# Four-layer residual convolution stack on eight images: group norm, split-fp16 banded matmuls, halo fetches by DMA, and hand-placed semaphores on all five queues

A Trainium2 kernel in raw Bass, reviewed for correctness before it was run.

## The reference

~~~python
import numpy as np
import jax
import jax.numpy as jnp
def _softmax(x, axis=-1):
    return jax.nn.softmax(x, axis=axis)
def _gelu(x):
    return jax.nn.gelu(x, approximate=True)
def _silu(x):
    return jax.nn.silu(x)
def _sigmoid(x):
    return jax.nn.sigmoid(x)
def _layernorm(x, axis=-1, eps=1e-5):
    m = jnp.mean(x, axis=axis, keepdims=True)
    v = jnp.var(x, axis=axis, keepdims=True)
    return (x - m) / jnp.sqrt(v + eps)
def _scatter_add(tgt, idx, src, axis=0):
    return tgt.at[idx].add(src)
def _segment_sum(src, seg, n):
    return jax.ops.segment_sum(src, seg, n)
kernel_name = 'mk_conv_preact_d4_conv_nchw16_39d9e1'
def setup_inputs(seed: int = 0):
    np.random.seed(seed)
    _w = jnp.asarray
    def _rec_inputs():
        import jax
        import jax.numpy as jnp
        _gk = jax.random.key(seed)
        x = -7.109e-05 + 0.9999 * jax.random.normal(jax.random.fold_in(_gk, 1), (8, 16, 512, 512), jnp.float32)
        return x
    x = _rec_inputs()
    def _L0_conv_setup():
        import jax, jax.numpy as jnp
        import numpy as np
        B, C_IN, H, W = (16, 16, 512, 512)
        C_OUT, KH, KW = (16, 3, 3)
        N_EXPERTS = 3
        key = jax.random.key(seed)
        k1, k2, k3, k4 = jax.random.split(key, 4)
        x = jax.random.normal(k1, (B, C_IN, H, W), dtype=jnp.float32)
        fan_in = C_IN * KH * KW
        bound = np.sqrt(6.0 / fan_in)
        w_experts = jax.random.uniform(k2, (N_EXPERTS, C_OUT, C_IN, KH, KW), minval=-bound, maxval=bound, dtype=jnp.float32)
        bias = jnp.zeros((C_OUT,), dtype=jnp.float32)
        fc_bound = 1.0 / np.sqrt(C_IN)
        fc_w = jax.random.uniform(k3, (N_EXPERTS, C_IN), minval=-fc_bound, maxval=fc_bound, dtype=jnp.float32)
        fc_b = jnp.zeros((N_EXPERTS,), dtype=jnp.float32)
        return {'x': x, 'w_experts': w_experts, 'bias': bias, 'fc_w': fc_w, 'fc_b': fc_b}
    _L0_conv_all = _L0_conv_setup()
    _L0_conv_in = {k: v for k, v in _L0_conv_all.items() if k in ('w_experts', 'bias', 'fc_w', 'fc_b', )}
    del _L0_conv_all
    def _L1_conv_setup():
        import jax, jax.numpy as jnp
        import numpy as np
        K_SIZE = 3
        PAD = K_SIZE // 2
        def _diag_L(n, k):
            half = k // 2
            d = np.zeros(n, dtype=np.float32)
            d[:half] = 1.0
            d[n - half:] = 1.0
            if 2 * half < k:
                d[half] = 1.0
            return d
        def _circular_pad(w, H, W, k, p):
            w = jnp.roll(jnp.pad(jnp.flip(w, -1), ((0, 0), (0, 0), (0, 0), (0, W - k))), -p, axis=-1)
            w = jnp.roll(jnp.pad(jnp.flip(w, -2), ((0, 0), (0, 0), (0, H - k), (0, 0))), -p, axis=-2)
            return w
        key = jax.random.key(seed)
        kx, kw = jax.random.split(key)
        x = jax.random.normal(kx, (16, 16, 256, 256), dtype=jnp.float32)
        weight = jax.random.normal(kw, (16, 16, 3, 3), dtype=jnp.float32) * (2.0 / (16 * 9)) ** 0.5
        return {'x': x, 'weight': weight}
    _L1_conv_all = _L1_conv_setup()
    _L1_conv_in = {k: v for k, v in _L1_conv_all.items() if k in ('weight', )}
    del _L1_conv_all
    def _L2_conv_setup():
        import jax, jax.numpy as jnp
        import numpy as np
        K_SIZE = 3
        PAD = K_SIZE // 2
        def _diag_L(n, k):
            half = k // 2
            d = np.zeros(n, dtype=np.float32)
            d[:half] = 1.0
            d[n - half:] = 1.0
            if 2 * half < k:
                d[half] = 1.0
            return d
        def _circular_pad(w, H, W, k, p):
            w = jnp.roll(jnp.pad(jnp.flip(w, -1), ((0, 0), (0, 0), (0, 0), (0, W - k))), -p, axis=-1)
            w = jnp.roll(jnp.pad(jnp.flip(w, -2), ((0, 0), (0, 0), (0, H - k), (0, 0))), -p, axis=-2)
            return w
        key = jax.random.key(seed)
        kx, kw = jax.random.split(key)
        x = jax.random.normal(kx, (16, 16, 256, 256), dtype=jnp.float32)
        weight = jax.random.normal(kw, (16, 16, 3, 3), dtype=jnp.float32) * (2.0 / (16 * 9)) ** 0.5
        return {'x': x, 'weight': weight}
    _L2_conv_all = _L2_conv_setup()
    _L2_conv_in = {k: v for k, v in _L2_conv_all.items() if k in ('weight', )}
    del _L2_conv_all
    def _L3_conv_setup():
        import jax, jax.numpy as jnp
        import numpy as np
        KERNEL = 5
        PADDING = 2
        key = jax.random.key(seed)
        k1, k2 = jax.random.split(key)
        x = jax.random.normal(k1, (16, 16, 512, 512), dtype=jnp.float32)
        filter_w = jax.random.normal(k2, (16, 16, KERNEL), dtype=jnp.float32)
        return {'x': x, 'filter_w': filter_w}
    _L3_conv_all = _L3_conv_setup()
    _L3_conv_in = {k: v for k, v in _L3_conv_all.items() if k in ('filter_w', )}
    del _L3_conv_all
    return {
        "x": x,
        "L0_conv_w_experts": _L0_conv_in["w_experts"],
        "L0_conv_bias": _L0_conv_in["bias"],
        "L0_conv_fc_w": _L0_conv_in["fc_w"],
        "L0_conv_fc_b": _L0_conv_in["fc_b"],
        "L1_conv_weight": _L1_conv_in["weight"],
        "L2_conv_weight": _L2_conv_in["weight"],
        "L3_conv_filter_w": _L3_conv_in["filter_w"],
    }
def reference(x, L0_conv_w_experts, L0_conv_bias, L0_conv_fc_w, L0_conv_fc_b, L1_conv_weight, L2_conv_weight, L3_conv_filter_w):
    import jax
    import jax.numpy as jnp
    def _L0_conv_ref(x, w_experts, bias, fc_w, fc_b):
        import jax, jax.numpy as jnp
        import numpy as np
        B, C_IN, H, W = (16, 16, 512, 512)
        C_OUT, KH, KW = (16, 3, 3)
        N_EXPERTS = 3
        pooled = x.mean(axis=(2, 3))
        routing = jax.nn.softmax(pooled @ fc_w.T + fc_b, axis=1)
        kernels = jnp.einsum('bn,noihw->boihw', routing, w_experts)
        xp = jnp.pad(x, ((0, 0), (0, 0), (1, 1), (1, 1)), mode='reflect')
        def conv_one(xi, ki):
            return jax.lax.conv_general_dilated(xi[None], ki, window_strides=(1, 1), padding='VALID', dimension_numbers=('NCHW', 'OIHW', 'NCHW'))[0]
        out = jax.vmap(conv_one)(xp, kernels)
        return out + bias[None, :, None, None]
    def _L1_conv_ref(x, weight):
        import jax, jax.numpy as jnp
        import numpy as np
        K_SIZE = 3
        PAD = K_SIZE // 2
        def _diag_L(n, k):
            half = k // 2
            d = np.zeros(n, dtype=np.float32)
            d[:half] = 1.0
            d[n - half:] = 1.0
            if 2 * half < k:
                d[half] = 1.0
            return d
        def _circular_pad(w, H, W, k, p):
            w = jnp.roll(jnp.pad(jnp.flip(w, -1), ((0, 0), (0, 0), (0, 0), (0, W - k))), -p, axis=-1)
            w = jnp.roll(jnp.pad(jnp.flip(w, -2), ((0, 0), (0, 0), (0, H - k), (0, 0))), -p, axis=-2)
            return w
        B, Ci, H, W = x.shape
        k, p = (K_SIZE, PAD)
        w_pad = _circular_pad(weight, H, W, k, p)
        dL = jnp.asarray(np.outer(_diag_L(H, k), _diag_L(W, k)))
        Lw = jnp.fft.fft2(w_pad * dL)
        Kx = jnp.fft.ifft2(x, norm='ortho')
        z = jnp.einsum('oihw,bihw->bohw', Lw, Kx)
        y = jnp.fft.fft2(z, norm='ortho')
        return jnp.real(y).astype(x.dtype)
    def _L2_conv_ref(x, weight):
        import jax, jax.numpy as jnp
        import numpy as np
        K_SIZE = 3
        PAD = K_SIZE // 2
        def _diag_L(n, k):
            half = k // 2
            d = np.zeros(n, dtype=np.float32)
            d[:half] = 1.0
            d[n - half:] = 1.0
            if 2 * half < k:
                d[half] = 1.0
            return d
        def _circular_pad(w, H, W, k, p):
            w = jnp.roll(jnp.pad(jnp.flip(w, -1), ((0, 0), (0, 0), (0, 0), (0, W - k))), -p, axis=-1)
            w = jnp.roll(jnp.pad(jnp.flip(w, -2), ((0, 0), (0, 0), (0, H - k), (0, 0))), -p, axis=-2)
            return w
        B, Ci, H, W = x.shape
        k, p = (K_SIZE, PAD)
        w_pad = _circular_pad(weight, H, W, k, p)
        dL = jnp.asarray(np.outer(_diag_L(H, k), _diag_L(W, k)))
        Lw = jnp.fft.fft2(w_pad * dL)
        Kx = jnp.fft.ifft2(x, norm='ortho')
        z = jnp.einsum('oihw,bihw->bohw', Lw, Kx)
        y = jnp.fft.fft2(z, norm='ortho')
        return jnp.real(y).astype(x.dtype)
    def _L3_conv_ref(x, filter_w):
        import jax, jax.numpy as jnp
        import numpy as np
        KERNEL = 5
        PADDING = 2
        k = filter_w.shape[-1]
        kernel = filter_w[..., :, None] * jnp.eye(k, dtype=filter_w.dtype)
        out = jax.lax.conv_general_dilated(x, kernel, window_strides=(1, 1), padding=((PADDING, PADDING), (PADDING, PADDING)), dimension_numbers=('NCHW', 'OIHW', 'NCHW'))
        return out
    def _gn(v, G=8, eps=1e-5):
        B_, C_, H_, W_ = v.shape
        g = v.reshape(B_, G, C_ // G, H_, W_)
        m = jnp.mean(g, axis=(2, 3, 4), keepdims=True)
        s = jnp.var(g, axis=(2, 3, 4), keepdims=True)
        return ((g - m) / jnp.sqrt(s + eps)).reshape(v.shape)
    def _ln_c(v, eps=1e-6):
        m = jnp.mean(v, axis=1, keepdims=True)
        s = jnp.var(v, axis=1, keepdims=True)
        return (v - m) / jnp.sqrt(s + eps)
    def _ln_t(v, eps=1e-5):
        m = jnp.mean(v, axis=-1, keepdims=True)
        s = jnp.var(v, axis=-1, keepdims=True)
        return (v - m) / jnp.sqrt(s + eps)
    def _to_tokens(v):
        B_, C_, H_, W_ = v.shape
        return v.reshape(B_, C_, H_ * W_).transpose(0, 2, 1)
    def _from_tokens(t, like):
        B_, C_, H_, W_ = like.shape
        return t.transpose(0, 2, 1).reshape(B_, C_, H_, W_)
    x = x + _L0_conv_ref(_gn(x), L0_conv_w_experts, L0_conv_bias, L0_conv_fc_w, L0_conv_fc_b)
    x = x + _L1_conv_ref(_gn(x), L1_conv_weight)
    x = x + _L2_conv_ref(_gn(x), L2_conv_weight)
    x = x + _L3_conv_ref(_gn(x), L3_conv_filter_w)
    return x
_drawn_inputs = setup_inputs
def setup_inputs(seed=0):
    import zlib
    import numpy as np
    out = dict(_drawn_inputs(seed))
    spreads = {'L0_conv_bias': (0.0, 0.285), 'L0_conv_fc_b': (0.0, 0.307)}
    factors = {'L0_conv_fc_w': 198.039}
    for name, (base, spread) in spreads.items():
        noise = np.random.default_rng([zlib.crc32(name.encode()), seed]).standard_normal(out[name].shape)
        drawn = base * np.exp(spread * noise) if base else spread * noise
        out[name] = jnp.asarray(drawn.astype(out[name].dtype))
    for name, factor in factors.items():
        out[name] = (out[name] * factor).astype(out[name].dtype)
    return out
~~~

## The kernel

A first version; none has passed the check yet.

The kernel keeps one whole image in SBUF, eight rows by sixteen channels on the partitions, and runs all four pre-norm residual convolutions on it before it is stored and the next image is loaded behind it. Each layer normalises 32-row units into a four-slot ring as fp16 high and low parts. It convolves them with banded weight matrices on the tensor engine and adds the rows that cross block borders through small halo matmuls. The row order keeps rows 0 and 7 together and rotates with the block; in layers 0 to 2 the rows that need a halo fill one 32-partition quadrant. Layer 0 mixes its expert kernels on chip from the routing softmax.

~~~python
import concourse.bass as bass
from concourse import mybir
from contextlib import ExitStack
N_IMG, C, H, W = 8, 16, 512, 512
P = 128
ROWS = P // C
BLOCKS = 4
UNITS = H // (ROWS * BLOCKS)
Q = 32
LAYERS = 4
PAD = 2
WP = W + 2 * PAD
SLOTS = 4
HALF = BLOCKS // 2
TAPS = [3, 3, 3, 5]
EXPERTS = 3
GROUP_EPS = 1e-5
SPLIT_SCALE = 64.0
ROW_ORDER = [0, 7, 1, 6, 2, 3, 4, 5]
SQUARE_PIECES = [(-1, -1), (8, -1), (-1, 0), (8, 0), (-1, 1), (8, 1)]
DIAGONAL_PIECES = [(-2, -2), (-1, -1), (8, 1), (9, 2), (-1, -2), (8, 2)]
def row_partition(row, rho):
    at = ROW_ORDER.index(row)
    return Q * ((at // 2 + rho) % 4) + C * (at % 2)
def build(nc, x, experts, bands, consts, small, out):
    fp32, fp16 = mybir.dt.float32, mybir.dt.float16
    ALU, ACT, AX = mybir.AluOpType, mybir.ActivationFunctionType, mybir.AxisListType
    NT = [t * P for t in TAPS]
    E_COLS = NT[0] + Q
    HALVES = [32, 33, 33, 32]
    HALVES_IMG = sum(HALVES)
    BAND_COLS = [BLOCKS * NT[1] + Q, BLOCKS * NT[2] + Q, BLOCKS * NT[3] + 2 * Q]
    DMA = 16
    ctx = ExitStack()
    with ctx:
        def sb(name, shape, dt):
            return ctx.enter_context(nc.sbuf_tensor(name, shape, dt))
        def sem(name):
            return ctx.enter_context(nc.semaphore(name))
        image = sb("image", [P, UNITS, BLOCKS, W], fp32)
        split = sb("split", [P, SLOTS, BLOCKS, 2, WP], fp16)
        halo = sb("halo", [P, 2, BLOCKS, 2, WP], fp16)
        normed = sb("normed", [P, 2, HALF, W], fp32)
        wrap = sb("wrap", [P, 2, WP], fp16)
        main_w = [sb(f"main_w{l}", [P, 2, BLOCKS, TAPS[l], P], fp16) for l in range(LAYERS)]
        halo_w = [sb(f"halo_w{l}", [P, 2, 1 + (l == 3), Q], fp16) for l in range(LAYERS)]
        stats = sb("stats", [P, UNITS, BLOCKS, 6], fp32)
        group_avg = sb("group_avg", [P, P], fp32)
        turns = sb("turns", [P, 3, P], fp32)
        ones = sb("ones", [P, P], fp32)
        tiny = sb("tiny", [P, 2 * EXPERTS + 1], fp32)
        agg = sb("agg", [P, 2], fp32)
        mean = sb("mean", [P, 1], fp32)
        dev = sb("dev", [P, 1], fp32)
        var_p = sb("var_p", [P, 1], fp32)
        var_eps = sb("var_eps", [P, 1], fp32)
        minus_half = sb("minus_half", [P, 1], fp32)
        root = sb("root", [P, 1], fp32)
        newton = sb("newton", [P, 2], fp32)
        scale = sb("scale", [P, 1], fp32)
        shift = sb("shift", [P, 1], fp32)
        zed = sb("zed", [P, EXPERTS], fp32)
        logits = sb("logits", [P, EXPERTS], fp32)
        top = sb("top", [P, 2], fp32)
        expd = sb("expd", [P, EXPERTS], fp32)
        total = sb("total", [P, 2], fp32)
        routing = sb("routing", [P, EXPERTS], fp32)
        psum = ctx.enter_context(nc.psum_tensor("psum", [P, 2, BLOCKS, W], fp32))
        fc_w, fc_b, bias = tiny[:, 0:EXPERTS], tiny[:, EXPERTS:2 * EXPERTS], tiny[:, 2 * EXPERTS:2 * EXPERTS + 1]
        last_slot = split[:, SLOTS - 1, :, :, :].rearrange("p b s w -> p (b s w)").bitcast(fp32)
        expert_w = last_slot[:, 0:EXPERTS * E_COLS].rearrange("p (e c) -> p e c", e=EXPERTS)
        mixed_w = last_slot[:, EXPERTS * E_COLS:(EXPERTS + 1) * E_COLS]
        mean_ps, var_ps, logit_ps = psum[:, 0, 0, 0:1], psum[:, 0, 1, 0:1], psum[:, 0, 2, 0:EXPERTS]
        stage = image[:, 12:15, :, :].rearrange("p u b w -> p (u b w)")
        x_in = [sem(f"x_in{k}") for k in range(4)]
        x_out = [sem(f"x_out{k}") for k in range(4)]
        halo_in = [sem(f"halo_in{k}") for k in range(4)]
        row0_in = sem("row0_in")
        consts_in = sem("consts_in")
        bands_in = sem("bands_in")
        experts_in = sem("experts_in")
        fixed_high = sem("fixed_high")
        fixed_low = sem("fixed_low")
        filled = sem("filled")
        high_done = sem("high_done")
        low_done = sem("low_done")
        split_done = sem("split_done")
        bias_done = sem("bias_done")
        conv_done = sem("conv_done")
        y_done = sem("y_done")
        stats_done = sem("stats_done")
        agg_done = sem("agg_done")
        mean_done = sem("mean_done")
        var_p_done = sem("var_p_done")
        var_done = sem("var_done")
        var_eps_done = sem("var_eps_done")
        root_done = sem("root_done")
        scalars_done = sem("scalars_done")
        zed_done = sem("zed_done")
        logit_done = sem("logit_done")
        top_done = sem("top_done")
        exp_done = sem("exp_done")
        mixed_done = sem("mixed_done")
        turned_done = sem("turned_done")
        mix_high = sem("mix_high")
        mix_low = sem("mix_low")
        dve_step = sem("dve_step")
        block = ctx.enter_context(nc.Block())
        def unit_no(img, layer, u):
            return img * (LAYERS * UNITS) + (layer * UNITS) + u
        def half_no(img, layer, u, h):
            return img * HALVES_IMG + u * 2 + (sum(HALVES[:layer]) + (HALVES[layer] - 32) + h)
        PIECES = 3 * [SQUARE_PIECES] + [DIAGONAL_PIECES]
        HALO_DMAS = [BLOCKS * len(pieces) for pieces in PIECES]
        def halo_level(img, layer, k, i):
            return img * (DMA * 4 * sum(HALO_DMAS)) + i * (DMA * HALO_DMAS[layer]) + \
                DMA * (4 * sum(HALO_DMAS[:layer]) + HALO_DMAS[layer])
        UNIT_DMAS = BLOCKS * 4
        def rows_of(t, img, i, k, rho, pair):
            first, second = ROW_ORDER[2 * pair], ROW_ORDER[2 * pair + 1]
            v = t[bass.ds(img, 1)].rearrange("o c (i k f r) w -> (o r) c i k f w", k=4, f=BLOCKS, r=ROWS)
            return v[first:second + 1:second - first, :, bass.ds(i, 1), k, rho, :]
        def image_rows(i, k, rho, pair):
            q = Q * ((pair + rho) % 4)
            v = image[:, :, :, :].rearrange("p (i k) b w -> p i k b w", k=4)
            return v[q:q + Q, bass.ds(i, 1), k, rho, :]
        @block.sync
        def _(sp):
            def load_unit(img, i, k):
                for rho in range(BLOCKS):
                    for pair in range(4):
                        sp.dma_start(image_rows(i, k, rho, pair), rows_of(x, img, i, k, rho, pair)).then_inc(x_in[k], DMA)
            def store_unit(img, i, k):
                for rho in range(BLOCKS):
                    for pair in range(4):
                        sp.dma_start(rows_of(out, img, i, k, rho, pair), image_rows(i, k, rho, pair)).then_inc(x_out[k], DMA)
            def row_pair(t, first, col):
                a = t[first:first + C, 0, col:col + W]
                return bass.AP(a.tensor, a.offset, [list(a.ap[0]), [1, WP + W]])
            def neighbour(layer, u, rho, row):
                k, side = u % 4, rho + row // ROWS
                if side < 0 and u == 0:
                    if layer == 0:
                        return split[:, k, 0, :, :], row_partition(-row, 0)
                    return wrap[:, :, :], (row_partition(7, 3) if layer < 3 else Q)
                if side >= BLOCKS and u == UNITS - 1:
                    if layer == 0:
                        return split[:, k, 3, :, :], row_partition(6, 3)
                    return wrap[:, :, :], (row_partition(0, 0) if layer < 3 else Q)
                return split[:, (k + side // BLOCKS) % SLOTS, side % BLOCKS, :, :], row_partition(row % ROWS, side % BLOCKS)
            def fetch_halo(layer, u, k):
                for rho in range(BLOCKS):
                    for n, (row, col) in enumerate(PIECES[layer]):
                        source, first = neighbour(layer, u, rho, row)
                        sp.dma_start(row_pair(halo[:, k % 2, rho, :, :], C * n, 0),
                                     row_pair(source, first, PAD + col)).then_inc(halo_in[k], DMA)
            def halo_step(img, layer, i, k, u):
                if u >= 2:
                    level = sp.to_reg(unit_no(img, layer, i * 4 + k - 1))
                    sp.wait_ge(bands_in, DMA)
                    sp.wait_ge(conv_done, level)
                ahead = half_no(img, layer, i * 4 + k + 1, 1) if u < UNITS - 1 else half_no(img, layer, UNITS, 0)
                level = sp.to_reg(ahead)
                sp.wait_ge(bands_in, DMA)
                sp.wait_ge(split_done, level)
                fetch_halo(layer, u, k)
            def store_step(img, i, k):
                level = sp.to_reg(unit_no(img, 3, i * 4 + k + 1))
                sp.wait_ge(bands_in, DMA)
                sp.wait_ge(y_done, level)
                store_unit(img, i, k)
            def reload_step(img, i, k):
                with sp.If(img < N_IMG - 1):
                    level = sp.to_reg(img * (4 * UNIT_DMAS * DMA) + (i * (UNIT_DMAS * DMA) + UNIT_DMAS * DMA))
                    sp.wait_ge(bands_in, DMA)
                    sp.wait_ge(x_out[k], level)
                    level = sp.to_reg(img * (4 * UNIT_DMAS * DMA) + (i * (UNIT_DMAS * DMA) + 4 * UNIT_DMAS * DMA))
                    sp.wait_ge(bands_in, DMA)
                    sp.wait_ge(x_in[k], level)
                    load_unit(nc.s_assert_within(img + 1, 1, N_IMG - 1, skip_runtime_bounds_check_because="only images before the last come here"), i, k)
            sp.dma_start(stage[:, 0:sum(BAND_COLS)], bands).then_inc(bands_in, DMA)
            sp.dma_start(group_avg[:, :], consts[:, 0:P]).then_inc(consts_in, DMA)
            sp.dma_start(turns[:, :, :].rearrange("p t m -> p (t m)"), consts[:, P:4 * P]).then_inc(consts_in, DMA)
            sp.dma_start(tiny[:, :], small).then_inc(consts_in, DMA)
            for u in range(UNITS):
                i, k = divmod(u, 4)
                if u >= 4:
                    sp.wait_ge(x_in[k], UNIT_DMAS * DMA * i)
                if u == 12:
                    sp.wait_ge(fixed_low, 6)
                load_unit(0, i, k)
            sp.wait_ge(filled, 2)
            with sp.Fori(0, N_IMG) as img:
                sp.wait_ge(agg_done, img * LAYERS + 1)
                sp.dma_start(expert_w, experts).then_inc(experts_in, DMA)
                for layer in range(3):
                    halo_step(img, layer, 0, 0, 0)
                    if layer > 0:
                        sp.dma_start(wrap[0:C, :, :], split[0:C, 0, 0, :, :]).then_inc(row0_in, DMA)
                        level = sp.to_reg(img * (2 * DMA) + layer * DMA)
                        sp.wait_ge(bands_in, DMA)
                        sp.wait_ge(row0_in, level)
                    for u in range(1, 4):
                        halo_step(img, layer, 0, u, u)
                    with sp.Fori(1, 3) as i:
                        for k in range(4):
                            halo_step(img, layer, i, k, 4 + k)
                    for u in range(12, UNITS):
                        halo_step(img, layer, 3, u % 4, u)
                halo_step(img, 3, 0, 0, 0)
                halo_step(img, 3, 0, 1, 1)
                for u in range(2, 4):
                    halo_step(img, 3, 0, u, u)
                    store_step(img, 0, u - 2)
                    if u == 3:
                        reload_step(img, 0, 0)
                with sp.Fori(1, 3) as i:
                    for k in range(4):
                        halo_step(img, 3, i, k, 4 + k)
                        store_step(img, *((i, k - 2) if k >= 2 else (i - 1, k + 2)))
                        reload_step(img, *((i, k - 3) if k >= 3 else (i - 1, k + 1)))
                for u in range(12, UNITS):
                    halo_step(img, 3, 3, u % 4, u)
                    store_step(img, *divmod(u - 2, 4))
                    reload_step(img, *divmod(u - 3, 4))
                for u in range(UNITS, UNITS + 2):
                    store_step(img, *divmod(u - 2, 4))
                    reload_step(img, *divmod(u - 3, 4))
                reload_step(img, *divmod(UNITS - 1, 4))
            for k in range(4):
                sp.wait_ge(x_out[k], N_IMG * 4 * UNIT_DMAS * DMA)
        @block.gpsimd
        def _(pool):
            def pad_columns(layer, t):
                def col(w, n=1):
                    return t[..., PAD + w:PAD + w + n] if len(t.shape) == 3 else t[:, :, :, PAD + w:PAD + w + n]
                if layer == 3:
                    nc.gpsimd.memset(col(-2, 2), 0.0)
                    return nc.gpsimd.memset(col(W, 2), 0.0)
                left, right = (1, W - 2) if layer == 0 else (W - 1, 0)
                nc.gpsimd.tensor_copy(col(-1), col(left))
                return nc.gpsimd.tensor_copy(col(W), col(right))
            def pad_half(img, layer, i, k, h):
                level = pool.to_reg(half_no(img, layer, i * 4 + k, h + 1))
                pool.wait_ge(filled, 2)
                pool.wait_ge(low_done, level)
                pad_columns(layer, split[:, k, HALF * h:HALF * h + HALF, :, :]).then_inc(split_done, 1)
            nc.gpsimd.memset(wrap[:, :, :], 0.0)
            for col in (0, WP - PAD):
                nc.gpsimd.memset(split[:, :, :, :, col:col + PAD], 0.0)
            nc.gpsimd.memset(ones[:, :], 1.0)
            nc.gpsimd.memset(minus_half[:, :], -0.5).then_inc(filled, 1)
            pool.wait_ge(filled, 1)
            nc.gpsimd.memset(halo[3 * Q:4 * Q, :, :, :, :], 0.0).then_inc(filled, 1)
            pool.wait_ge(filled, 2)
            with pool.Fori(0, N_IMG) as img:
                for layer in range(LAYERS):
                    pool.wait_ge(var_eps_done, img * LAYERS + layer + 1)
                    nc.gpsimd.tensor_tensor(root[:, :], var_eps[:, :], minus_half[:, :], ALU.pow).then_inc(root_done, 1)
                    if layer in (1, 2):
                        level = pool.to_reg(half_no(img, layer, 0, 0))
                        pool.wait_ge(filled, 2)
                        pool.wait_ge(low_done, level)
                        pad_columns(layer, wrap[:, :, :]).then_inc(split_done, 1)
                    pad_half(img, layer, 0, 0, 0)
                    pad_half(img, layer, 0, 0, 1)
                    for k in range(1, 4):
                        for h in range(2):
                            pad_half(img, layer, 0, k, h)
                    with pool.Fori(1, 4) as i:
                        for k in range(4):
                            for h in range(2):
                                pad_half(img, layer, i, k, h)
        @block.scalar
        def _(act):
            def image_part(i, k, first, n):
                v = image[:, :, :, :].rearrange("p (i k) b w -> p (i k b) w", k=4)
                return v[:, bass.ds(i * (4 * BLOCKS) + (k * BLOCKS + first), n), :]
            def high_half(img, layer, i, k, h):
                n = (HALVES[layer] - 32 + 2 * k + h) % 2
                first_two = isinstance(i, int) and i == 0 and 2 * k + h + HALVES[layer] - 32 < 2
                if not first_two:
                    act.wait_ge(low_done, half_no(img, layer, i * 4 + k, h - 1))
                source = image_part(i, k, HALF * h, HALF)
                nc.scalar.activation(normed[:, n, :, :], source, ACT.Identity, bias=shift[:, :], scale=scale[:, :])
                nc.scalar.activation(split[:, k, HALF * h:HALF * h + HALF, 0, PAD:PAD + W], source, ACT.Identity,
                                     bias=shift[:, :], scale=scale[:, :]).then_inc(high_done, 1)
            def high_unit(img, layer, i, k, wait_slot):
                if wait_slot:
                    act.wait_ge(conv_done, unit_no(img, layer, i * 4 + k - 3))
                    back = (i - 1, k + 1) if k < 3 else (i, 0)
                    act.wait_ge(halo_in[(k + 1) % 4], halo_level(img, layer, (k + 1) % 4, back[0]))
                for h in range(2):
                    high_half(img, layer, i, k, h)
                if layer == 0:
                    level = act.to_reg(half_no(img, layer, i * 4 + k, 2))
                    act.wait_ge(bands_in, DMA)
                    act.wait_ge(high_done, level)
                    whole = image_part(i, k, 0, BLOCKS)
                    nc.scalar.activation(whole, whole, ACT.Identity, bias=bias, scale=1.0).then_inc(bias_done, 1)
            act.wait_ge(bands_in, DMA)
            at = 0
            for layer in (1, 2, 3):
                for t in (main_w[layer], halo_w[layer]):
                    v = t[:, 0].rearrange("p a t m -> p (a t m)") if t is main_w[layer] else t[:, 0].rearrange("p a m -> p (a m)")
                    n = v.shape[1]
                    nc.scalar.activation(v, stage[:, at:at + n], ACT.Copy, scale=SPLIT_SCALE).then_inc(fixed_high, 1)
                    at += n
            with act.Fori(0, N_IMG) as img:
                for layer in range(LAYERS):
                    act.wait_ge(scalars_done, img * LAYERS + layer + 1)
                    if layer in (1, 2):
                        source = image[3 * Q:4 * Q, UNITS - 1, BLOCKS - 1, :]
                        nc.scalar.activation(normed[3 * Q:4 * Q, 0, 0, :], source, ACT.Identity,
                                             bias=shift[3 * Q:4 * Q, :], scale=scale[3 * Q:4 * Q, :])
                        nc.scalar.activation(wrap[3 * Q:4 * Q, 0, PAD:PAD + W], source, ACT.Identity,
                                             bias=shift[3 * Q:4 * Q, :], scale=scale[3 * Q:4 * Q, :]).then_inc(high_done, 1)
                    for k in range(3):
                        high_unit(img, layer, 0, k, False)
                        if layer == 0 and k == 0:
                            act.wait_ge(top_done, img + 1)
                            nc.scalar.activation(expd[:, :], logits[:, :], ACT.Exp, bias=top[:, 1:2], scale=1.0,
                                                 accum_out=total[:, 0:1]).then_inc(exp_done, 1)
                    if layer == 0:
                        act.wait_ge(mixed_done, img + 1)
                        nc.scalar.copy(main_w[0][:, 0, 0].rearrange("p t m -> p (t m)"), mixed_w[:, 0:NT[0]]).then_inc(mix_high, 1)
                        nc.scalar.copy(halo_w[0][:, 0, 0], mixed_w[:, NT[0]:E_COLS]).then_inc(mix_high, 1)
                        for rho in range(1, BLOCKS):
                            act.wait_ge(turned_done, img * 3 + rho)
                            nc.scalar.copy(main_w[0][:, 0, rho].rearrange("p t m -> p (t m)"),
                                           psum[:, 1, rho - 1, 0:NT[0]]).then_inc(mix_high, 1)
                        act.wait_ge(mix_low, img * 5 + 5)
                    high_unit(img, layer, 0, 3, False)
                    with act.Fori(1, 4) as i:
                        for k in range(4):
                            high_unit(img, layer, i, k, True)
        @block.vector
        def _(dve):
            done = [0]
            def image_blocks(i, k, first, n):
                v = image[:, :, :, :].rearrange("p u b w -> p (u b) w")
                return v[:, bass.ds(i * (4 * BLOCKS) + (k * BLOCKS + first), n), :]
            def low_half(img, layer, i, k, h):
                n = (HALVES[layer] - 32 + 2 * k + h) % 2
                dve.wait_ge(high_done, half_no(img, layer, i * 4 + k, h + 1))
                nc.vector.tensor_tensor(split[:, k, HALF * h:HALF * h + HALF, 1, PAD:PAD + W], normed[:, n, :, :],
                                        split[:, k, HALF * h:HALF * h + HALF, 0, PAD:PAD + W],
                                        ALU.subtract).then_inc(low_done, 1)
            def low_unit(img, layer, i, k):
                low_half(img, layer, i, k, 0)
                low_half(img, layer, i, k, 1)
            def statistics(i, k):
                v = stats[:, :, :, :].rearrange("p u b s -> p (u b) s")
                for b in range(BLOCKS):
                    last = nc.vector.bn_stats(v[:, bass.ds(i * (4 * BLOCKS) + (k * BLOCKS + b), 1), :].rearrange("p o s -> p (o s)"),
                                              image_blocks(i, k, b, 1).rearrange("p o w -> p (o w)"))
                last.then_inc(stats_done, 1)
            def output_unit(img, layer, i, k):
                dve.wait_ge(conv_done, unit_no(img, layer, i * 4 + k + 1))
                if layer == 0:
                    dve.wait_ge(bias_done, img * UNITS + i * 4 + k + 1)
                x_unit = image_blocks(i, k, 0, BLOCKS)
                nc.vector.scalar_tensor_tensor(x_unit, psum[:, k % 2, :, :], 1.0 / SPLIT_SCALE ** 2, x_unit,
                                               ALU.mult, ALU.add).then_inc(y_done, 1)
                if layer < 3:
                    dve.wait_ge(y_done, unit_no(img, layer, i * 4 + k + 1))
                    statistics(i, k)
            def next_statistics(img, i, k):
                with dve.If(img < N_IMG - 1):
                    dve.wait_ge(x_in[k], img * (4 * UNIT_DMAS * DMA) + (i * (UNIT_DMAS * DMA) + 5 * UNIT_DMAS * DMA))
                    statistics(i, k)
            at, n_done = 0, 0
            for layer in (1, 2, 3):
                for t in (main_w[layer], halo_w[layer]):
                    names = "p a t m -> p (a t m)" if t is main_w[layer] else "p a m -> p (a m)"
                    high, low = t[:, 0].rearrange(names), t[:, 1].rearrange(names)
                    n, n_done = high.shape[1], n_done + 1
                    dve.wait_ge(fixed_high, n_done)
                    nc.vector.scalar_tensor_tensor(low, stage[:, at:at + n], SPLIT_SCALE, high,
                                                   ALU.mult, ALU.subtract).then_inc(fixed_low, 1)
                    at += n
            for u in range(UNITS):
                dve.wait_ge(x_in[u % 4], UNIT_DMAS * DMA * (u // 4 + 1))
                statistics(*divmod(u, 4))
            dve.wait_ge(consts_in, 3 * DMA)
            with dve.Fori(0, N_IMG) as img:
                done[0] = 0
                def step(instruction):
                    done[0] += 1
                    instruction.then_inc(dve_step, 1)
                    dve.wait_ge(dve_step, img * STEPS_ALL + done[0])
                STEPS_ALL = 4 * 4 + 6
                for layer in range(LAYERS):
                    level = dve.to_reg(img * (LAYERS * UNITS) + (layer + 1) * UNITS)
                    dve.wait_ge(consts_in, 3 * DMA)
                    dve.wait_ge(stats_done, level)
                    nc.vector.bn_aggr(agg[:, :], stats[:, :, :, :].rearrange("p u b s -> p (u b s)")).then_inc(agg_done, 1)
                    dve.wait_ge(mean_done, img * LAYERS + layer + 1)
                    nc.vector.tensor_copy(mean[:, :], mean_ps)
                    step(nc.vector.tensor_tensor(dev[:, :], agg[:, 0:1], mean_ps, ALU.subtract))
                    nc.vector.scalar_tensor_tensor(var_p[:, :], dev[:, :], dev[:, :], agg[:, 1:2],
                                                   ALU.mult, ALU.add).then_inc(var_p_done, 1)
                    dve.wait_ge(var_done, img * LAYERS + layer + 1)
                    nc.vector.tensor_scalar(var_eps[:, :], var_ps, GROUP_EPS, None, ALU.add).then_inc(var_eps_done, 1)
                    dve.wait_ge(root_done, img * LAYERS + layer + 1)
                    step(nc.vector.scalar_tensor_tensor(newton[:, 0:1], root[:, :], var_eps[:, :], root[:, :],
                                                        ALU.mult, ALU.mult))
                    step(nc.vector.tensor_scalar(newton[:, 1:2], newton[:, 0:1], -0.5, 1.5, ALU.mult, ALU.add))
                    step(nc.vector.scalar_tensor_tensor(scale[:, :], root[:, :], SPLIT_SCALE, newton[:, 1:2],
                                                        ALU.mult, ALU.mult))
                    nc.vector.scalar_tensor_tensor(shift[:, :], mean[:, :], -1.0, scale[:, :],
                                                   ALU.mult, ALU.mult).then_inc(scalars_done, 1)
                    if layer == 0:
                        nc.vector.tensor_scalar(zed[:, :], fc_w, dev[:, :], scale[:, :], ALU.mult, ALU.mult).then_inc(zed_done, 1)
                        low_unit(img, layer, 0, 0)
                        dve.wait_ge(logit_done, img + 1)
                        step(nc.vector.scalar_tensor_tensor(logits[:, :], logit_ps, 1.0 / (SPLIT_SCALE * ROWS), fc_b,
                                                            ALU.mult, ALU.add))
                        step(nc.vector.reduce_max(top[:, 0:1], logits[:, :], AX.X))
                        nc.vector.tensor_scalar(top[:, 1:2], top[:, 0:1], -1.0, None, ALU.mult).then_inc(top_done, 1)
                        dve.wait_ge(exp_done, img + 1)
                        step(nc.vector.reciprocal(total[:, 1:2], total[:, 0:1]))
                        step(nc.vector.tensor_scalar(routing[:, :], expd[:, :], total[:, 1:2], SPLIT_SCALE, ALU.mult, ALU.mult))
                        dve.wait_ge(experts_in, img * DMA + DMA)
                        step(nc.vector.tensor_scalar(mixed_w, expert_w[:, 0, :], routing[:, 0:1], None, ALU.mult))
                        step(nc.vector.scalar_tensor_tensor(mixed_w, expert_w[:, 1, :], routing[:, 1:2], mixed_w,
                                                            ALU.mult, ALU.add))
                        nc.vector.scalar_tensor_tensor(mixed_w, expert_w[:, 2, :], routing[:, 2:3], mixed_w,
                                                       ALU.mult, ALU.add).then_inc(mixed_done, 1)
                        low_unit(img, layer, 0, 1)
                        low_unit(img, layer, 0, 2)
                        dve.wait_ge(mix_high, img * 5 + 1)
                        nc.vector.tensor_tensor(main_w[0][:, 1, 0].rearrange("p t m -> p (t m)"), mixed_w[:, 0:NT[0]],
                                                main_w[0][:, 0, 0].rearrange("p t m -> p (t m)"), ALU.subtract).then_inc(mix_low, 1)
                        dve.wait_ge(mix_high, img * 5 + 2)
                        nc.vector.tensor_tensor(halo_w[0][:, 1, 0], mixed_w[:, NT[0]:E_COLS], halo_w[0][:, 0, 0],
                                                ALU.subtract).then_inc(mix_low, 1)
                        for rho in range(1, BLOCKS):
                            dve.wait_ge(mix_high, img * 5 + 2 + rho)
                            nc.vector.tensor_tensor(main_w[0][:, 1, rho].rearrange("p t m -> p (t m)"), psum[:, 1, rho - 1, 0:NT[0]],
                                                    main_w[0][:, 0, rho].rearrange("p t m -> p (t m)"), ALU.subtract).then_inc(mix_low, 1)
                    else:
                        if layer < 3:
                            dve.wait_ge(high_done, half_no(img, layer, 0, 0))
                            nc.vector.tensor_tensor(wrap[3 * Q:4 * Q, 1, PAD:PAD + W], normed[3 * Q:4 * Q, 0, 0, :],
                                                    wrap[3 * Q:4 * Q, 0, PAD:PAD + W], ALU.subtract).then_inc(low_done, 1)
                        for k in range(3):
                            low_unit(img, layer, 0, k)
                    def four_units(i, first):
                        for k in range(4):
                            low_unit(img, layer, *((i, 3) if k == 0 else (i + 1, k - 1)))
                            output_unit(img, layer, i, k)
                            if layer == 3 and (k >= 2 or not first):
                                next_statistics(img, *((i, k - 2) if k >= 2 else (i - 1, k + 2)))
                    four_units(0, True)
                    with dve.Fori(1, 3) as i:
                        four_units(i, False)
                    for k in range(4):
                        if k == 0:
                            low_unit(img, layer, 3, 3)
                        output_unit(img, layer, 3, k)
                        if layer == 3:
                            next_statistics(img, *divmod(12 + k - 2, 4))
                    if layer == 3:
                        next_statistics(img, 3, 2)
                        next_statistics(img, 3, 3)
                assert done[0] == STEPS_ALL, done
        @block.tensor
        def _(pe):
            def conv_unit(img, layer, i, k, first):
                if not first:
                    pe.wait_ge(y_done, unit_no(img, layer, i * 4 + k - 1))
                pe.wait_ge(split_done, half_no(img, layer, i * 4 + k, 2))
                into, taps, w = psum[:, k % 2, :, :], TAPS[layer], main_w[layer]
                for rho in range(BLOCKS):
                    for t in range(taps):
                        at = PAD + t - taps // 2
                        for w_part, x_part in ((0, 0), (0, 1), (1, 0)):
                            nc.tensor.matmul(into[:, rho, :], w[:, w_part, rho, t, :], split[:, k, rho, x_part, at:at + W],
                                             start=(t == 0 and w_part == 0 and x_part == 0), stop=False, skip_group_check=True)
                pe.wait_ge(halo_in[k], halo_level(img, layer, k, i))
                for w_part, x_part in ((0, 0), (0, 1), (1, 0)):
                    for pair in range(1 + (layer == 3)):
                        for rho in range(BLOCKS):
                            q = Q * ((rho + pair) % 4)
                            last = nc.tensor.matmul(into[q:q + Q, rho, :], halo_w[layer][:, w_part, pair, :],
                                                    halo[:, k % 2, rho, x_part, 0:W], start=False, stop=(w_part == 1),
                                                    tile_position=(0, q), skip_group_check=True)
                last.then_inc(conv_done, 1)
            pe.wait_ge(filled, 2)
            pe.wait_ge(consts_in, 3 * DMA)
            pe.wait_ge(fixed_low, 6)
            with pe.Fori(0, N_IMG) as img:
                for layer in range(LAYERS):
                    pe.wait_ge(agg_done, img * LAYERS + layer + 1)
                    nc.tensor.matmul(mean_ps, group_avg[:, :], agg[:, 0:1], start=True, stop=True).then_inc(mean_done, 1)
                    pe.wait_ge(var_p_done, img * LAYERS + layer + 1)
                    nc.tensor.matmul(var_ps, group_avg[:, :], var_p[:, :], start=True, stop=True).then_inc(var_done, 1)
                    if layer == 0:
                        pe.wait_ge(zed_done, img + 1)
                        nc.tensor.matmul(logit_ps, ones[:, :], zed[:, :], start=True, stop=True).then_inc(logit_done, 1)
                        pe.wait_ge(mixed_done, img + 1)
                        mixed = mixed_w[:, 0:NT[0]].rearrange("p (t m) -> p t m", t=TAPS[0])
                        for rho in range(1, BLOCKS):
                            turned = psum[:, 1, rho - 1, 0:NT[0]].rearrange("p (t m) -> p t m", t=TAPS[0])
                            nc.tensor.matmul(turned[:, :, Q * rho:P], turns[:, rho - 1, :], mixed[:, :, 0:P - Q * rho],
                                             start=True, stop=True, skip_group_check=True)
                            nc.tensor.matmul(turned[:, :, 0:Q * rho], turns[:, rho - 1, :], mixed[:, :, P - Q * rho:P],
                                             start=True, stop=True, skip_group_check=True).then_inc(turned_done, 1)
                        pe.wait_ge(mix_low, img * 5 + 5)
                    pe.wait_ge(scalars_done, img * LAYERS + layer + 1)
                    for k in range(4):
                        conv_unit(img, layer, 0, k, k < 2)
                    with pe.Fori(1, 4) as i:
                        for k in range(4):
                            conv_unit(img, layer, i, k, False)
def lay_out(L0_conv_w_experts, L0_conv_bias, L0_conv_fc_w, L0_conv_fc_b, L1_conv_weight, L2_conv_weight, L3_conv_filter_w):
    import numpy as np
    def banded(w, rho):
        m = np.zeros((P, 3, P), np.float32)
        for ro in range(ROWS):
            for kh in range(3):
                ri = ro + kh - 1
                if 0 <= ri < ROWS:
                    a, b = row_partition(ri, rho), row_partition(ro, rho)
                    m[a:a + C, :, b:b + C] = w[:, :, kh, :].transpose(1, 2, 0)
        return m
    def halo_banded(w):
        m = np.zeros((P, Q), np.float32)
        for t in range(3):
            m[Q * t:Q * t + C, 0:C] = w[:, :, 0, t].T
            m[Q * t + C:Q * t + Q, C:Q] = w[:, :, 2, t].T
        return m
    def diagonal(f, rho):
        m = np.zeros((P, 5, P), np.float32)
        for ro in range(ROWS):
            for t in range(5):
                ri = ro + t - 2
                if 0 <= ri < ROWS:
                    a, b = row_partition(ri, rho), row_partition(ro, rho)
                    m[a:a + C, t, b:b + C] = f[:, :, t].T
        return m
    def halo_diagonal(f):
        m = np.zeros((P, 2, Q), np.float32)
        outs = [(0, 0), (0, 0), (0, 1), (0, 1), (1, 0), (1, 1)]
        for n, ((_, shift), (pair, second)) in enumerate(zip(DIAGONAL_PIECES, outs)):
            m[C * n:C * n + C, pair, C * second:C * second + C] = f[:, :, shift + 2].T
        return m
    experts = np.zeros((P, EXPERTS, 3 * P + Q), np.float32)
    for e in range(EXPERTS):
        experts[:, e, 0:3 * P] = banded(L0_conv_w_experts[e], 0).reshape(P, 3 * P)
        experts[:, e, 3 * P:] = halo_banded(L0_conv_w_experts[e])
    parts = []
    for w in (L1_conv_weight, L2_conv_weight):
        w = w[:, :, ::-1, ::-1]
        parts += [banded(w, rho).reshape(P, 3 * P) for rho in range(BLOCKS)] + [halo_banded(w)]
    parts += [diagonal(L3_conv_filter_w, rho).reshape(P, 5 * P) for rho in range(BLOCKS)]
    parts += [halo_diagonal(L3_conv_filter_w).reshape(P, 2 * Q)]
    bands = np.ascontiguousarray(np.concatenate(parts, axis=1))
    consts = np.zeros((P, 4 * P), np.float32)
    partition = np.arange(P)
    group = (partition % C) // 2
    consts[:, 0:P] = np.where(group[:, None] == group[None, :], np.float32(1.0 / (P // (C // 2))), np.float32(0.0))
    for t in range(1, 4):
        consts[partition, t * P + (partition + Q * t) % P] = 1.0
    small = np.zeros((P, 2 * EXPERTS + 1), np.float32)
    for r in range(ROWS):
        small[C * r:C * r + C, 0:EXPERTS] = L0_conv_fc_w.T
        small[C * r:C * r + C, EXPERTS:2 * EXPERTS] = L0_conv_fc_b
        small[C * r:C * r + C, 2 * EXPERTS] = L0_conv_bias
    return experts, bands, consts, small
def kernel(x, L0_conv_w_experts, L0_conv_bias, L0_conv_fc_w, L0_conv_fc_b, L1_conv_weight, L2_conv_weight, L3_conv_filter_w):
    import numpy as np
    import concourse.bacc as bacc
    from concourse.bass_utils import run_bass_kernel_spmd
    weights = [np.asarray(a) for a in (L0_conv_w_experts, L0_conv_bias, L0_conv_fc_w, L0_conv_fc_b,
                                       L1_conv_weight, L2_conv_weight, L3_conv_filter_w)]
    experts, bands, consts, small = lay_out(*weights)
    arrays = {"x": np.ascontiguousarray(x), "experts": experts, "bands": bands, "consts": consts, "small": small}
    nc = bacc.Bacc("TRN2", target_bir_lowering=False, num_devices=1, dynamic_dma_scratch_size=1024)
    aps = [nc.dram_tensor(n, a.shape, mybir.dt.from_np(a.dtype), kind="ExternalInput").ap() for n, a in arrays.items()]
    out = nc.dram_tensor("out", (N_IMG, C, H, W), mybir.dt.float32, kind="ExternalOutput").ap()
    build(nc, *aps, out)
    result = run_bass_kernel_spmd(nc, [arrays], core_ids=[0])
    return result.results[0]["out"]
~~~

## The check

The check is the build for the chip, then a run in the instruction-level simulator with its race detector on. The run must end, and the outputs must be finite and agree with the reference within bounds. The ways it can end:

A. it passes
B. a data race: two accesses to the same memory (SBUF, PSUM or DRAM) that nothing orders, a PSUM bank conflict among them
C. a semaphore race: a wait that different increments can meet, or an increment or clear that is not ordered with a wait and can change what the wait sees
D. deadlock or hang: instructions wait on each other for ever, whether the build finds the cycle, the simulator stops, or the run times out
E. NaN or inf turns up in an output or on the way
F. wrong values: finite, but they differ from the reference by more than the check allows
G. a read of memory that was never written or still holds another tile's data, or an access out of bounds
H. the build refuses the kernel: no space, an operand or instruction that the hardware rules do not allow, or a check of the builder such as low-precision accumulation
I. the chip stops the program with an error

## The review, before the run

**SBUF space.** `image` takes 131072 bytes per partition, `split` 33024, `halo` 16512, `normed` 8192 and the main weights 28672. With the rest, the total is about 224.5 thousand of 229376 bytes. It fits only because `dynamic_dma_scratch_size=1024`. PSUM is exactly eight banks.

**Split ring.** ACT overwrites a slot after `conv_done` covers unit u-4 and `halo_in[(k + 1) % 4]` covers unit u-3, the last halo that reads that slot. Halos u-4 and u-5 follow from PE having waited for them. The row-0 copy into `wrap` is waited for before halo 1 is issued, so it is covered too. Safe.

**Halo buffers.** Unit u waits for `conv_done` through u-2 and for the first half of u+1. `halo_level` counts 24 DMAs of 16 per unit, so a group peaks at its own level before the next on that semaphore starts. The count reaches 49152 on each `halo_in`.

**Normed.** The two buffers alternate. `half_no` shifts by one in layers 1 and 2 for the wrap half. The `low_done` wait two halves back matches, and `first_two` skips correctly.

**Load, store, reload.** Reload waits for `x_out[k]` at exactly the current total, then for `x_in[k]` at all earlier loads. `next_statistics` waits for `img*1024 + i*256 + 1280`, which is four initial loads plus this one. The DVE wait for unit u-2 needs halo u+1 and store u-1, which need at most `low_unit(u+3)` and `output_unit(u)`. Both come earlier in DVE order, so there is no cycle. `stats_done` is 16, 32, 48, 64, then 80 at the next image.

**Layer 0 chain.** ACT runs unit 0 before waiting for `top_done`, and DVE needs only unit 0 before it. `mix_high` and `mix_low` are five each per image, `turned_done` three, `dve_step` 22. ACT writes slot 3, which aliases `expert_w`, only after `mix_low`. The expert load waits for `agg_done`, which follows every use of the previous image.

**PSUM.** Mean, variance and logits use banks 0 to 2 and the turned weights banks 4 to 6. PE starts unit 0 after `scalars_done` (and `mix_low` in layer 0). Units from 2 on wait for `y_done` of u-2. DVE reads one four-bank half while PE writes the other. The second `start=True` in a turned bank clears bits, not data (the Trainium skill, "PSUM — Partial Sum Buffer"), and nothing accumulates there.

**Mathematics.** The FFT layers reduce to a circular correlation with the doubly flipped kernel, as `lay_out` does. Reflect rows 1 and 510, wrap rows, zero rows and the diagonal pieces all map to the right partitions. Turning by `Q*rho` matches `banded(w, rho)`. The 64 × 64 scale is divided out. Values near 400 fit fp16, and the three products keep nearly fp32 accuracy.

**Least trusted place.** `row_pair` copies `WP + W` elements, including pad columns between the high and low parts. The expert load fills slot 3's pads with fp32 bytes. Layers 0 to 2 rewrite only indices 1 and 514. Index 0 of the low part is the low half of a word: word 258 lies in expert 0 and word 1290 in `mixed_w`. About one random half-word in 32 is an fp16 NaN or inf, so some travel into `halo` columns 512 to 515. The matmul reads `0:W` only, and layer 3 zeroes all pads, so no arithmetic sees them. This matters only if the simulator objects to a DMA that carries a NaN.

**Builder doubts.** The image DMAs pair `[32, 1, 512]` with `[2, 16, 1, 512]`, equal in count and order but not in shape. `(o r)` groups a size-one dimension. For the simulator rather than the builder: the mean matmul keeps its group check after conv groups whose matmuls all carry `skip_group_check=True`. None of these is plainly illegal.

Chances: A 53%, B 7%, C 3%, D 4%, E 10%, F 6%, G 3%, H 13%, I 1%.

Forecast: A

## The result

The version produced NaN or inf.

~~~text
NonfiniteError: split has 1 nan elements, 0.006079766536964981%
~~~

## The repair

A later version passed the same check. Against the failing version:

~~~diff
--- before.py
+++ after.py
@@ -244,6 +244,9 @@
                 level = pool.to_reg(half_no(img, layer, i * 4 + k, h + 1))
                 pool.wait_ge(filled, 2)
                 pool.wait_ge(low_done, level)
+                if layer == 0 and k == 3 and isinstance(i, int):
+                    for col in (0, WP - 1):
+                        nc.gpsimd.memset(split[:, k, HALF * h:HALF * h + HALF, :, col:col + 1], 0.0)
                 pad_columns(layer, split[:, k, HALF * h:HALF * h + HALF, :, :]).then_inc(split_done, 1)
             nc.gpsimd.memset(wrap[:, :, :], 0.0)
             for col in (0, WP - PAD):
~~~

## Why

**The fault.** `last_slot` lays the expert weights over ring slot 3: `expert_w = last_slot[:, 0:EXPERTS * E_COLS]`, with `mixed_w` after it. `E_COLS` is 416, so per partition fp32 words 0 to 1247 hold the experts and 1248 to 1663 hold the mix.

The start-up memsets zero the pad columns of `split` once. Then, in every image, `sp.dma_start(expert_w, experts)` and the DVE writes to `mixed_w` cover the pads of slot 3 that lie in words 0 to 1663. In layers 0 to 2, `pad_columns` rewrites only columns 1 and 514. Columns 0 and 515 keep pieces of fp32 weights.

**What the message measures.** One element is 0.006079766536964981% of 16448 elements, and 16448 = 16 × 1028. `row_pair` builds exactly that shape: `C` = 16 partitions by `WP + W` = 516 + 512 elements. The message names `split`, so the read is the source of a halo DMA in `fetch_halo`. The `wrap` copy reads 16 × 2 × 516 = 16512 elements and does not fit. A matmul's `split` operand has 128 × 512 elements and does not fit either.

**Where the NaN lies.** A piece with shift `col` reads 1028 elements from flat index 2 + `col`. In layers 0 to 2 the shift is -1, 0 or 1. Every piece therefore crosses the high part's column 515 and the low part's column 0.

- High column 515 is the upper half of a word. As fp16 it is NaN or inf only if the top five exponent bits of the fp32 value are all ones, which these small weights never have.
- Low column 0 of block b is the lower half of word 258(2b + 1). Those are mantissa bits, and about one random pattern in 32 is NaN or inf.

The first halo DMA to read slot 3 is unit 2's with `rho` = 3 and row 8. It takes block 0 of slot 3 on partitions 0 to 15, so word 258. That is column 258 of expert 0: tap 2, output channel 2, the centre band of row 0. It is nonzero on all of those 16 partitions, and also on 32 to 47 (input row 1), which no halo piece of layers 0 to 2 reads from block 0.

The other exposed read is unit 3's halo with `rho` = 1 and row 8. It takes word 1290 of the mix on partitions 64 to 79. The remaining pieces from slot 3 meet zero weights there, or block 3, whose word 1806 lies past the overlay. The message does not say which of the two reads it was.

**Where it goes.** In `halo` the leftover lands at high indices 512 to 515. The halo matmul reads `0:W`, and the main matmuls of three taps read columns 1 to 514. Layer 3 zeroes all four pad columns. By the code, the NaN never reaches an output.

**The repair.** The new lines zero columns 0 and `WP - 1` of both parts of slot 3. They run in unit 3 of layer 0 of every image, after `low_done` and before the copy that raises `split_done`. Halos 2 and later wait for that `split_done`, so they copy zeros. By then the weights are used up: ACT enters unit 3 only after `mix_low`.

The element that matters is column 0 of the low part. Column 515 and the high part's column 0 look like tidying, but a repair with column 0 alone was not run. The lines remove the non-finite bytes. Since no arithmetic consumed them, they satisfy the check and, by the code, leave the outputs unchanged. Output values of the failing version were not shown.

## On a chip

By the code the fault does no harm on a chip: the DMA is an fp16 copy without a cast, and the copied NaN lands in `halo` columns that no matmul reads. A plain DMA copy is a memcpy by the Trainium skill, "DMA: Bandwidth & Descriptors". No chip run is shown.

## The review in hindsight

The review named the cause in full: the pad elements inside `row_pair`, the fp32 bytes left by the expert load, column 0 of the low part, words 258 and 1290, and the rate of one in 32. It still forecast a pass, with E at 10%.

The step that went wrong is the weight given to "This matters only if the simulator objects to a DMA that carries a NaN." The condition was right as stated, but the review argued no weight for it and gave the whole of E 10%.

It also stopped short of the partitions. Tracing `neighbour` to unit 2, `rho` = 3, row 8 gives partitions 0 to 15, where word 258 is nonzero on all sixteen. At one in 32 that read alone carries a NaN or inf with a chance near 40%, and word 1290 adds sixteen more half-words, computed anew for each image. So a NaN in a copied operand was likely before any run, and the main open question was whether the check looks at DMA sources.

Its finding that no arithmetic sees the value agrees with the code.

## What to carry to other kernels

When a buffer is borrowed for data of another dtype, list every byte that the later user does not rewrite, pads included, and find each instruction that reads them. Setting pads once at start-up is not enough if the borrowing recurs in every trip. The check shown refused a DMA source that held one NaN although the code never computes with it, so under this check a copy with a floating-point dtype, such as this fp16 one, that spans a gap must find finite bytes in the gap. The lower half of an fp32 word read as fp16 is NaN or inf about once in 32 when its bits are random.
